# A change to a kernel

A Trainium2 kernel in raw Bass. Each change is traced through the code before it is run; then its result is given, and at the end why.

## The inputs

From the reference program:

~~~python
kernel_name = 'mk_audio_tower_d1_tok_audfeat256_r4_bad35e'
~~~

The reference program's inputs, by name, type and shape:

~~~text
x: float32 [64, 4, 256]
L0_tok_W1: float32 [64, 4]
L0_tok_b1: float32 [64]
L0_tok_W2: float32 [64, 64]
L0_tok_b2: float32 [64]
L0_tok_W3: float32 [64, 4]
L0_tok_b3: float32 [64]
L0_tok_W4: float32 [64, 64]
L0_tok_b4: float32 [64]
L0_attn_Wq: float32 [64, 64]
L0_attn_bq: float32 [64]
L0_attn_Wk: float32 [64, 64]
L0_attn_bk: float32 [64]
L0_attn_Wv: float32 [64, 64]
L0_attn_bv: float32 [64]
L0_attn_Wg: float32 [64, 192]
L0_attn_bg: float32 [192]
L0_attn_input_bias: float32 [64]
L0_attn_norm_scale: float32 [64]
L0_ffn_Wr: float32 [64, 8]
L0_ffn_br: float32 [8]
L0_ffn_W1: float32 [8, 64, 64]
L0_ffn_b1: float32 [8, 64]
L0_ffn_g1: float32 [8, 64]
L0_ffn_be1: float32 [8, 64]
L0_ffn_m1: float32 [8, 64]
L0_ffn_v1: float32 [8, 64]
L0_ffn_W2: float32 [8, 64, 64]
L0_ffn_b2: float32 [8, 64]
L0_ffn_g2: float32 [8, 64]
L0_ffn_be2: float32 [8, 64]
L0_ffn_m2: float32 [8, 64]
L0_ffn_v2: float32 [8, 64]
L0_ffn_Wo: float32 [8, 64, 64]
L0_ffn_bo: float32 [8, 64]
~~~

## The kernel

This version passes the check below. Parts that the changes do not touch are left out, as marked.

~~~python
from contextlib import ExitStack
import concourse.bass as bass
from concourse import mybir
F32 = mybir.dt.float32
ALU = mybir.AluOpType
ACT = mybir.ActivationFunctionType
AX_X = mybir.AxisListType.X
P = 128
D = 64
T = 256
NB = 64
GB = 8
SB = GB // 2
G = NB // GB
PC = SB * T
HC = PC // 2
C = 128
REF = 0.45
E = 8
LN_EXP, LN, EXP_TANH = "natural_log_exp_and_others", "natural_log", "exp_and_others"
EP = E // 2
# ... lines 22 to 24 left out
TOK_EPS, RMS_EPS, BN_EPS = 1e-5, 1e-8, 1e-3
ROWS = ["tok_b1", "tok_b2", "tok_b3", "tok_b4", "bq", "bk", "bv", "bgi", "bgf", "bgo", "input_bias", "norm_scale"]
BN_ROWS = ["b1", "g1", "be1", "m1", "v1", "b2", "g2", "be2", "m2", "v2"]
NM, NV, NBN = 4, len(ROWS), len(BN_ROWS) * EP
SCORE_BANK = (0, 1, 2, 3, 0, 1, 0, 1)
# ... lines 30 to 34 left out
def build(nc, x, tok_W1, tok_b1, tok_W2, tok_b2, tok_W3, tok_b3, tok_W4, tok_b4, Wq, bq, Wk, bk, Wv, bv,
          Wg, bg, input_bias, norm_scale, Wr, br, W1, b1, g1, be1, m1, v1, W2, b2, g2, be2, m2, v2, Wo, bo, out):
    with ExitStack() as ctx:
        def sb(name, shape):
            return ctx.enter_context(nc.sbuf_tensor(name, shape, F32))
        def sem(name):
            return ctx.enter_context(nc.semaphore(name))
        ident = sb("ident", [P, P])
# ... lines 43 to 46 left out
        cols = sb("cols", [P, NV + NBN])
        wac = sb("wac", [4, P])
# ... lines 49 to 57 stand in the diff
        bo_w = sb("bo_w", [E, P])
# ... lines 59 to 64 stand in the diff
        decay_ends = sb("decay_ends", [P, G * GB])
        X = sb("X", [4, GB * T])
        A = sb("A", [P, GB * T])
        CT = sb("CT", [P, PC])
# ... lines 69 to 71 left out
        SQ = sb("SQ", [P, PC])
        XC_IS = sb("XC_IS", [P, PC])
        RS_FS = sb("RS_FS", [P, PC])
        LF_UT = sb("LF_UT", [P, PC])
        LI = sb("LI", [P, PC])
        K_NN = sb("K_NN", [P, PC])
        KZ = sb("KZ", [P, 2, PC])
        Q = sb("Q", [P, PC])
        V = sb("V", [P, PC])
# ... lines 81 to 84 left out
        AT = sb("AT", [P, GB, 3 * C])
        ends = sb("ends", [P, GB])
        lam = sb("lam", [P, GB])
        SQL = sb("SQL", [P, PC])
        RSL = sb("RSL", [P, PC])
# ... lines 90 to 92 left out
        wide_i = ctx.enter_context(nc.sbuf_tensor("wide_i", [1, 1], mybir.dt.int32))
        sel = RSL[:, HC:HC + P]
        vk, m_row, mq = SQL[:, 0:HC], SQL[:, HC:PC], RSL[:, 0:HC]
        mix_rows = SQL[0:NM, 0:P]
        att_rows = SQL[0:NV - NM, 2 * P:3 * P]
# ... lines 98 to 108 stand in the diff
        wx = M[:, 16:32].rearrange("p (t e) -> p t e", t=2)
        wmx, wsm, wrc = M[:, 32:34], M[:, 34:36], M[:, 36:38]
        wt = Q[0:E, 0:T]
# ... lines 112 to 118 stand in the diff
        A3 = A[:, :].rearrange("p (n c) -> p n c", c=T)
        Z3 = Z[:, :].rearrange("p (n c) -> p n c", c=T)
# ... lines 121 to 123 left out
        half = [slice(0, D), slice(D, P)]
        def hs(h):
            return slice(HC * h, HC * h + HC)
        def tc(j):
            return slice(512 * j, 512 * j + 512)
        def rowsof(ap, c=T):
            return ap.rearrange("p (n c) -> p n c", c=c)
        def hh(a, h):
            return HH[:, bass.ds(a * PC + HC * h, HC)]
        def xn2(a, h):
            return XN2[:, bass.ds(a * PC + HC * h, HC)]
# ... lines 135 to 141 left out
        mix_loaded = sem("mix_loaded")
        bn_loaded = sem("bn_loaded")
        att_loaded = sem("att_loaded")
        ffn_loaded = sem("ffn_loaded")
        x_in = sem("x_in")
        w_cleared = sem("w_cleared")
        cleared = sem("cleared")
        id_ready = sem("id_ready")
        mask_ready = sem("mask_ready")
        mats = sem("mats")
        side_ready = sem("side_ready")
        setup_mm = sem("setup_mm")
        setup_out = sem("setup_out")
        derived = sem("derived")
# ... lines 156 to 161 stand in the diff
            "proj_mm", "f_out", "i_out", "k_out", "q_out", "v_out", "o_out", "kz_out",
            "f_abs", "f_exp", "f_log", "lf_out", "li_out", "m_out", "t1_out", "lf2_out", "lg_out",
# ... lines 164 to 166 left out
            "at_mm", "at_out", "ut_mm", "ut_out", "av_mm", "tmp_out", "hr_a", "hr_out", "o_h",
            "sqo_out", "rms_mm", "rms_add", "rr_ln", "rr_out", "y_out", "h2_out",
# ... lines 169 to 175 stand in the diff
                engine.wait_ge(semaphore, count)
        range_min, range_mm, range_all, wide_ready = (sem(n) for n in ("range_min", "range_mm", "range_all", "wide_ready"))
        feat_cleared, hr_cleared = sem("feat_cleared"), sem("hr_cleared")
        rec, bcast_mm = sem("rec"), sem("bcast_mm")
        REC = 7
        ahead = {n: sem("ahead_" + n) for n in ("l1_mm", "h1", "l2_mm", "h2")}
# ... lines 182 to 188 left out
        def plain_pass(engine, turn, prepare=None, again=None):
            engine.wait_ge(wide_ready, 1)
            wide = engine.value_load(wide_i[:, :], min_val=0, max_val=1)
            with engine.If(wide != 0):
                if prepare:
                    prepare()
                with engine.Fori(0, G) as g:
# ... lines 196 to 198 left out
                engine.wait_ge(s["feat_out"], 2 * SB * G)
                if again:
# ... lines 201 to 207 stand in the diff
            engine.dma_start(dst.rearrange("a (t d) -> a t d", t=2),
                             v.rearrange("(a t d) -> a t d", a=n, t=1).to_broadcast([n, 2, D]))\
                .then_inc(loaded, 16)
        block = ctx.enter_context(nc.Block())
        @block.sync
        def _(sp):
            def load_x(g):
                return sp.dma_start(X[:, :].rearrange("d (b l) -> d b l", l=T),
                                    x[bass.ds(g * GB, GB)].rearrange("b d l -> d b l"))
            with nc.allow_non_contiguous_dma(reason="weights of 64 x 4"):
                sp.dma_start(wac[:, 0:D], tok_W1.rearrange("o d -> d o")).then_inc(mix_loaded, 16)
                sp.dma_start(wac[:, D:P], tok_W3.rearrange("o d -> d o")).then_inc(mix_loaded, 16)
            for n, v in (("tok_b1", tok_b1), ("tok_b2", tok_b2), ("tok_b3", tok_b3), ("tok_b4", tok_b4)):
                load_rows(sp, n, v)
            load_x(0).then_inc(x_in, 16)
            sp.wait_ge(mix_loaded, 16 * N_MIX)
            sp.wait_ge(w_cleared, 2)
            for i, w in enumerate((Wg[:, D:2 * D], Wg[:, 0:D], Wk, Wq, Wv, Wg[:, 2 * D:3 * D])):
                for h in range(2):
                    sp.dma_start(wproj[half[h], i, D * h:D * h + D], w).then_inc(att_loaded, 16)
# ... lines 228 to 233 stand in the diff
            sp.wait_ge(wide_ready, 1)
            wide = sp.value_load(wide_i[:, :], min_val=0, max_val=1)
            with sp.If(wide != 0):
                with sp.Fori(0, G) as g:
                    sp.wait_ge(s["ac_mm"], 4 * (g + G))
                    load_x(g).then_inc(x_in, 16)
            ov = out.rearrange("(g s f n) (p r) d -> g s f p n (r d)", g=G, s=2, f=2, n=2, r=2)
            with sp.Fori(0, G) as g:
                for f in range(2):
                    for k in range(2):
                        sp.wait_ge(b["tr_out"], 4 * g + 2 * f + k + 1)
                        sp.dma_start(ov[bass.ds(g, 1), k, f].rearrange("a p n c -> (a p) n c"),
                                     OUTT[f][:, k]).then_inc(stored[f], 16)
            for f in range(2):
                sp.wait_ge(stored[f], 16 * 2 * G)
        @block.gpsimd
        def _(pool):
            nc.gpsimd.memset(w2_raw[:, :], 0.0).then_inc(w_cleared, 1)
            nc.gpsimd.memset(ident[:, :], 0.0).then_inc(id_ready, 1)
            pool.wait_ge(id_ready, 1)
# ... lines 254 to 260 stand in the diff
            nc.gpsimd.memset(M3[:, :, 0:1], 0.0).then_inc(cleared, 1)
            nc.gpsimd.memset(feat[:, :], 0.0).then_inc(cleared, 1)
# ... lines 263 to 265 left out
            pool.wait_ge(mask_ready, 1)
            for c in (0, 2):
# ... lines 268 to 284 stand in the diff
            pool.wait_ge(cleared, 6)
            pool.wait_ge(side_ready, 4)
            def turn(it, att, late, plain=False):
# ... lines 288 to 291 left out
                if att:
# ... lines 293 to 295 left out
                    for k in range(2):
                        nc.gpsimd.tensor_tensor(KZ[:, k, :], K_NN[:, :], side[:, k:k + 1].to_broadcast([P, PC]),
                                                ALU.mult).then_inc(s["kz_out"], 1)
# ... lines 299 to 303 left out
                if att:
# ... lines 305 to 314 left out
                    nc.gpsimd.tensor_tensor(LI[:, :], LI[:, :], NC_[:, :], ALU.add).then_inc(s["ar_out"], 1)
# ... lines 316 to 326 left out
                    nc.gpsimd.tensor_tensor(EO[:, :], EO[:, :], NC_[:, :], ALU.add).then_inc(s["ee_out"], 1)
# ... lines 328 to 335 left out
            with pool.Fori(3, G + 1) as it:
# ... lines 337 to 341 left out
            def clear_feat():
                pool.wait_ge(s["feat_out"], SB * G)
                pool.wait_ge(ahead["h2"], 2 * N_AHEAD)
                nc.gpsimd.memset(feat[:, :], 0.0).then_inc(feat_cleared, 1)
                nc.gpsimd.memset(U3[:, :, 0:1], 0.0).then_inc(feat_cleared, 1)
# ... lines 347 to 360 stand in the diff
            for h in range(2):
                act.dma_start(w2_raw[half[h], D * h:D * h + D], tok_W2).then_inc(mix_loaded, 16)
            act.dma_start(w4_raw.rearrange("o (t d) -> o t d", t=2),
                          tok_W4.rearrange("o (t d) -> o t d", t=1).to_broadcast([D, 2, D])).then_inc(mix_loaded, 16)
            nc.scalar.preload_act_table_set(LN_EXP)
            act.wait_ge(derived, 2)
            def inputs(it, js):
                for i in js:
                    j = JS[i]
                    act.wait_ge(s["ac_mm"], 4 * it + i + 1)
                    nc.scalar.activation(A3[half[0], 2 * j:2 * j + 2, :], rowsof(TB[j][half[0], :]), ACT.Identity,
                                         bias=a_bias[half[0], :]).then_inc(s["a_out"], 1)
                    nc.scalar.activation(A3[half[1], 2 * j:2 * j + 2, ::-1], rowsof(TB[j][half[0], :]), ACT.Identity,
                                         bias=a_bias[half[0], :]).then_inc(s["a_out"], 1)
            def relu(it, k, js):
                for i in js:
                    j = JS[i]
                    act.wait_ge(s["mix_add"], 28 * it + 4 * k + i + 1)
                    nc.scalar.activation(U3[:, 2 * j:2 * j + 2, 1:UW], Z3[:, 2 * j:2 * j + 2, :], ACT.Relu)\
                        .then_inc(s["mix_relu"], 1)
            def last_relu(it, js):
                for i in js:
                    j = JS_LAST[i]
                    act.wait_ge(s["mix_add"], 28 * it + 24 + i + 1)
                    nc.scalar.activation(UF3[half[0], 2 * j:2 * j + 2, 1:T], Z3[half[0], 2 * j:2 * j + 2, 0:T - 1],
                                         ACT.Relu).then_inc(s["uf_out"], 1)
                    nc.scalar.activation(UF3[half[1], 2 * j:2 * j + 2, 0:T - 1],
                                         Z3[half[1], 2 * j:2 * j + 2, T - 2::-1], ACT.Relu).then_inc(s["uf_out"], 1)
            def ahead_step(i, done=0):
                if i < N_AHEAD:
# ... lines 391 to 405 stand in the diff
                last = isinstance(it, int) and it == G
                last_late = isinstance(it, int) and it == G + 1
# ... lines 408 to 534 left out
                if att and not plain:
                    for h in range(2):
                        act.wait_ge(s["ut_mm"], 2 * a + h + 1)
                        nc.scalar.activation(LF_UT[:, hs(h)], QB[h][:, :], ACT.Identity).then_inc(s["ut_out"], 1)
# ... lines 539 to 544 left out
                if att and not plain:
                    act.wait_ge(s["lam_out"], a + 1)
                    for n in range(SB):
                        act.wait_ge(s["av_mm"], SB * a + n + 1)
                        nc.scalar.activation(SQ[:, C * n:C * n + C], QB[n][:, C:2 * C], ACT.Identity,
                                             scale=lam[:, 2 * n:2 * n + 1]).then_inc(s["tmp_out"], 1)
                if att:
                    act.wait_ge(s["ee_out"], a + 1)
                    nc.scalar.activation(EO[:, :], EO[:, :], ACT.Exp, scale=-1.0).then_inc(s["et_out"], 1)
                if mix:
                    for h in range(2):
                        act.wait_ge(s["fin_add"], 2 * it + h + 1)
                        nc.scalar.activation(hh(gm, h), Z[:, hs(h)], ACT.Relu, bias=c_bias).then_inc(s["h1_out"], 1)
# ... lines 558 to 560 left out
            act.wait_ge(setup_out, 5)
            for i, n in enumerate(("v1", "v2")):
# ... lines 563 to 572 stand in the diff
            plain_pass(act, turn, again=ahead_step)
            for t in range(2):
# ... lines 575 to 600 stand in the diff
            for _ in range(N_WARM):
                pe.matmul(QB[0][:, 0:P], ident[:, :], ident[:, :], start=True, stop=True)
            pe.wait_ge(mix_loaded, 16 * N_MIX)
            pe.transpose(TB[0][:, 0:P], w2_raw, ident[:, :]).then_inc(setup_mm, 1)
            pe.transpose(TB[1][:, 0:D], w4_raw, ident[0:D, 0:D]).then_inc(setup_mm, 1)
            pe.transpose(TB[2][:, 0:NM], mix_rows, ident[0:NM, 0:NM]).then_inc(setup_mm, 1)
            pe.wait_ge(setup_out, 3)
            pe.wait_ge(cleared, 6)
            def inputs(it, js):
                for j in js:
                    pe.matmul(TB[j][:, :], wac[:, :], X[:, tc(j)], start=True, stop=True).then_inc(s["ac_mm"], 1)
# ... lines 612 to 630 left out
            def scores(a, bs):
                for bb in bs:
                    k, n = bb // SB, bb % SB
                    bank = QB[SCORE_BANK[bb]]
# ... lines 635 to 645 left out
            def values(a, n):
# ... lines 647 to 650 left out
                for c, w in ((0, T), (1, C)):
                    for k in range(2):
                        mm = pe.matmul(QB[n][half[k], T * c:T * c + w],
                                       LF_UT[:, C * (2 * n + c) + D * k:C * (2 * n + c) + D * k + D],
                                       AT[:, SB * k + n, T * c:T * c + w], start=True, stop=True)
                mm.then_inc(s["av_mm"], 1)
            def final(it, h):
                pe.wait_ge(s["uf_out"], 8 * it + 4 * h + 4)
                for k in range(2):
# ... lines 660 to 680 stand in the diff
                last = isinstance(it, int) and it == G
                last_late = isinstance(it, int) and it == G + 1
                if plain:
                    settle(pe, it, mix, att, late)
                if mix:
                    pe.wait_ge(x_in, 16 * it + 16)
                    after(pe, s["mix_add"], 28 * it)
# ... lines 688 to 767 left out
                if att and not plain:
                    for h in range(2):
                        pe.wait_ge(s["u_out"], 2 * a + h + 1)
                        pe.wait_ge(s["at_out"], GB * a + 6 + h + 1)
                        for c in range(4):
                            mm = pe.transpose(QB[h][:, C * c:C * c + C], V[:, HC * h + C * c:HC * h + C * c + C],
# ... lines 774 to 800 left out
            pe.wait_ge(att_loaded, 16 * N_ATT)
            pe.transpose(QB[2][:, 0:NV - NM], att_rows, ident[0:NV - NM, 0:NV - NM]).then_inc(setup_mm, 1)
            pe.wait_ge(bn_loaded, 16 * N_BN)
            pe.transpose(QB[3][:, 0:NBN], bn_rows, ident[0:NBN, 0:NBN]).then_inc(setup_mm, 1)
            pe.wait_ge(setup_out, 5)
            pe.wait_ge(mats, 9)
            turn(1, True, True, False)
# ... lines 808 to 814 stand in the diff
            pe.transpose(QB[0][0:1, 0:P], wide_f[:, 0:1], ident[:, :]).then_inc(range_mm, 1)
# ... lines 816 to 820 left out
            pe.wait_ge(bn_ready, 8)
            for t in range(2):
                pe.matmul(QB[t][:, 0:E], feat[:, P * t:P * t + P], wr[:, :], start=True, stop=False)
                pe.matmul(QB[t][:, 0:E], ones_row[:, :], br_row[:, :], start=False, stop=True)\
                    .then_inc(b["lg_mm"], 1)
            pe.wait_ge(ahead["h2"], 2 * N_AHEAD)
            for t in range(2):
                pe.wait_ge(b["wb"], t + 1)
                for p in range(EP):
                    mm = pe.matmul(TB[p][:, P * t:P * t + P], wb[:, t, P * p:P * p + P], ident[:, :],
                                   start=True, stop=True)
            mm.then_inc(b["w_mm"], 1)
# ... lines 833 to 896 stand in the diff
                for h in range(2):
                    nc.vector.memset(side[half[h], k:k + 1], float(h == k)).then_inc(side_ready, 1)
            for m, v in ((mean_mat, 1.0 / D), (sum_mat, 1.0)):
                for h in range(2):
                    nc.vector.memset(m[half[h], D * h:D * h + D], v).then_inc(mats, 1)
                    nc.vector.memset(m[half[h], D * (1 - h):D * (1 - h) + D], 0.0).then_inc(mats, 1)
            dve.wait_ge(mats, 8)
            dve.wait_ge(id_ready, 2)
            nc.vector.tensor_tensor(center_mat[:, :], ident[:, :], mean_mat[:, :], ALU.subtract).then_inc(mats, 1)
            for i, (dst, src) in enumerate(((w2T[:, :], TB[0][:, 0:P]), (w4T[:, :], TB[1][:, 0:D]),
                                            (cols[:, 0:NM], TB[2][:, 0:NM]))):
                dve.wait_ge(setup_mm, i + 1)
                nc.vector.tensor_copy(dst, src).then_inc(setup_out, 1)
            dve.wait_ge(setup_out, 3)
            nc.vector.tensor_tensor(a_bias, col("tok_b1"), col("tok_b2"), ALU.add).then_inc(derived, 1)
            nc.vector.scalar_tensor_tensor(out=c_bias, in0=col("tok_b4"), scalar=2.0, in1=col("tok_b3"),
                                           op0=ALU.mult, op1=ALU.add).then_inc(derived, 1)
            dve.wait_ge(cleared, 6)
            dve.wait_ge(mask_ready, 3)
            def add(it, k, js):
                for i, j in enumerate(js):
                    dve.wait_ge(s["mix_mm"], 28 * it + 4 * k + i + 1)
                    nc.vector.tensor_tensor(Z[:, tc(j)], TB[j][:, :], A[:, tc(j)], ALU.add).then_inc(s["mix_add"], 1)
# ... lines 920 to 1099 left out
            nc.vector.tensor_copy(cols[:, NM:NV], QB[2][:, 0:NV - NM]).then_inc(setup_out, 1)
# ... lines 1101 to 1103 left out
            nc.vector.tensor_scalar(neg_bf, col("bgf"), -1.0, None, ALU.mult).then_inc(derived, 1)
            nc.vector.tensor_scalar(bias_i, col("bgi"), col("input_bias"), 0.1, ALU.add, ALU.mult).then_inc(derived, 1)
            nc.vector.tensor_scalar(neg_bo, col("bgo"), -1.0, None, ALU.mult).then_inc(derived, 1)
            nc.vector.tensor_scalar(out_scale, col("norm_scale"), RMS_SCALE ** 0.5, None, ALU.mult)\
# ... lines 1108 to 1111 left out
            for i, (gn, bn, mn) in enumerate((("g1", "b1", "m1"), ("g2", "b2", "m2"))):
                nc.vector.tensor_tensor(bn_s[:, i, :], bn_s[:, i, :], bn_cols(gn), ALU.mult).then_inc(bn_ready, 1)
                nc.vector.tensor_tensor(bn_t[:, i, :], bn_cols(bn), bn_cols(mn), ALU.subtract).then_inc(bn_ready, 1)
            dve.wait_ge(bn_ready, 4)
            nc.vector.tensor_tensor(bn_t[:, :, :], bn_t[:, :, :], bn_s[:, :, :], ALU.mult).then_inc(bn_ready, 1)
# ... lines 1117 to 1123 stand in the diff
                turn(it, True, True, True)
            turn(G, False, True, True)
# ... lines 1126 to 1133 left out
            for t in range(2):
                dve.wait_ge(b["lg_mm"], t + 1)
                nc.vector.tensor_reduce(wmx[:, t:t + 1], QB[t][:, 0:E], AX_X, ALU.max).then_inc(b["mx"], 1)
            dve.wait_ge(b["mx"], 2)
            nc.vector.tensor_scalar(wmx, wmx, -1.0, None, ALU.mult).then_inc(b["nmx"], 1)
# ... lines 1139 to 1141 left out
            for t in range(2):
                nc.vector.tensor_scalar(wn[:, t, :], wx[:, t, :], wrc[:, t:t + 1], None, ALU.mult)\
                    .then_inc(b["wn"], 1)
            for t in range(2):
                dve.wait_ge(b["wn"], t + 1)
# ... lines 1147 to 1196 stand in the diff
        "ffn_m1", "ffn_v1", "ffn_W2", "ffn_b2", "ffn_g2", "ffn_be2", "ffn_m2", "ffn_v2", "ffn_Wo", "ffn_bo"]
def kernel(**inputs):
# ... lines 1199 to 1211 left out
~~~

## The check

Each version is built for the chip and then run in the instruction-level simulator with its race detector on. The run must end, and the outputs must be finite and agree with the reference within bounds. A version can fail by a data race, a semaphore race, a deadlock, NaN or inf, wrong values, a read of memory that it has not written, or a refusal by the build. The simulator fills memory that was never written with NaN and refuses most reads of bytes that still belong to an earlier tile. The race detector takes semaphore waits and drains, with what follows from them, as order. Queue order serves between TensorE's matmuls and transposes, except in the row-tile case below; on another engine it does not order a compute instruction's write after an earlier compute instruction's read, whatever the distance. It also counts as data races, when nothing orders them, two engines on one PSUM bank and 32-partition quadrant, reads included; two matmuls from different row tiles of one tiling mode into one bank and quadrant; and two Pool instructions in which different Q7 cores both read or both write the same 16 partitions, the cores being counted from each operand's start partition. A wait on an engine's compute instruction covers its earlier compute instructions. Most reads of SBUF or PSUM bytes last written under another tensor's name are refused, padding included.

## Change 1, to the kernel above

~~~diff
--- before.py
+++ after.py
@@ -49,9 +49,11 @@
         w2T = sb("w2T", [P, P])
         w4T = sb("w4T", [P, D])
         wproj = sb("wproj", [P, 6, P])
-        fw1 = sb("fw1", [P, 2, EP, P])
+        fw1 = sb("fw1", [P, EP, P])
         fw2 = sb("fw2", [P, EP, P])
         fwo = sb("fwo", [P, EP, D])
+        fwo_sw = sb("fwo_sw", [P, EP, D])
+        fwo_t = sb("fwo_t", [P, EP, P])
         wr = sb("wr", [P, E])
         br_row = sb("br_row", [1, E])
         ones_row = sb("ones_row", [1, P])
@@ -59,6 +61,8 @@
         col2 = sb("col2", [P, 8])
         bn_s = sb("bn_s", [P, 2, EP])
         bn_t = sb("bn_t", [P, 2, EP])
+        t2_pos = sb("t2_pos", [P, 2, EP])
+        t2_neg = sb("t2_neg", [P, 2, EP])
         HH = sb("HH", [P, NB // 2 * T])
         XN2 = sb("XN2", [P, NB // 2 * T])
         feat = sb("feat", [P, T])
@@ -98,11 +102,12 @@
         bn_rows = SQL[0:NBN, P:2 * P]
         w2_raw = RSL[:, 0:P]
         w4_raw = RSL[0:D, P:2 * P]
+        g_rows, v_rows = XN2[:, 6 * PC:7 * PC], XN2[:, 7 * PC:8 * PC]
         H1 = [A[:, 0:1024].rearrange("p (s c) -> p s c", s=2), A[:, 1024:2048].rearrange("p (s c) -> p s c", s=2)]
         H2 = [Z[:, 0:1024].rearrange("p (s c) -> p s c", s=2), Z[:, 1024:2048].rearrange("p (s c) -> p s c", s=2)]
         H2_AHEAD = [CT[:, :], Z[:, 1024:2048], U[:, 0:1024], KZ[:, 0, :], KZ[:, 1, :], RS_FS[:, :], Z[:, 0:1024]]
         H2_AHEAD = [v.rearrange("p (s c) -> p s c", s=2) for v in H2_AHEAD]
-        WM = AT[:, 0:4, 0:T]
+        WM = [AT[:, 0:4, 0:T], AT[:, 4:8, 0:T]]
         BOW = LF_UT[:, 0:T]
         wb = K_NN[:, :].rearrange("p (t c) -> p t c", t=2)
         wn = M[:, 0:16].rearrange("p (t e) -> p t e", t=2)
@@ -112,7 +117,8 @@
         R1 = [SQ[:, 0:512], SQ[:, 512:1024]]
         RES = [XC_IS[:, 0:512], XC_IS[:, 512:1024]]
         OUTT = [V[:, 512 * f:512 * f + 512].rearrange("p (s n c) -> p s n c", s=2, n=2) for f in range(2)]
-        TB = [ctx.enter_context(nc.psum_tensor(f"TB{j}", [P, 512], F32)) for j in range(4)]
+        TBALL = ctx.enter_context(nc.psum_tensor("TB", [P, 2048], F32))
+        TB = [TBALL[:, 512 * j:512 * j + 512] for j in range(4)]
         QB = [ctx.enter_context(nc.psum_tensor(f"QB{j}", [P, 512], F32)) for j in range(4)]
         U3 = U[:, :].rearrange("p (n c) -> p n c", c=UW)
         UF3 = UF[:, :].rearrange("p (n c) -> p n c", c=UW)
@@ -156,6 +162,12 @@
         bn_ln = sem("bn_ln")
         bn_rs = sem("bn_rs")
         bn_ready = sem("bn_ready")
+        rows_loaded = sem("rows_loaded")
+        rows_ln = sem("rows_ln")
+        rows_rs = sem("rows_rs")
+        rows_out = sem("rows_out")
+        t2_ready = sem("t2_ready")
+        folded = sem("folded")
         s = {n: sem(n) for n in (
             "ac_mm", "a_out", "c_out", "u0_out", "mix_relu", "mix_mm", "mix_add", "uf_out", "fin_mm", "fin_add", "h1_out",
             "lnc_mm", "sq_out", "xc_out", "var_mm", "rs_ln", "rs_out", "xn_out",
@@ -169,7 +181,7 @@
             "l2c_mm", "sq2_out", "xc2_out", "var2_mm", "rs2_ln", "rs2_out", "xn2_out", "feat_out")}
         b = {n: sem("b_" + n) for n in (
             "lg_mm", "mx", "nmx", "ex", "rc", "wn", "wb", "w_mm", "w_out", "wt_mm", "wt_out", "bo_mm", "bo_out",
-            "l1_mm", "h1", "l2_mm", "h2", "hw", "l3_mm", "res_a", "res", "tr_mm", "tr_out")}
+            "ws_out", "l1_mm", "h1", "l2_mm", "h2", "hw", "l3_mm", "res_a", "res", "tr_mm", "tr_out")}
         stored = [sem("b_stored0"), sem("b_stored1")]
         def after(engine, semaphore, count):
             if not isinstance(count, int) or count > 0:
@@ -201,7 +213,7 @@
                     for i in range(N_AHEAD + 1):
                         again(i, N_AHEAD)
         N_AHEAD = 2 * EP - 1
-        N_MIX, N_ATT, N_FFN, N_BN = NM + 5, 18, 11, len(BN_ROWS)
+        N_MIX, N_ATT, N_FFN, N_BN = NM + 5, 18, 13, len(BN_ROWS)
         def load_rows(engine, name, v):
             i, n = ROWS.index(name), 3 if v is bg else 1
             dst, loaded = (mix_rows[i:i + n, :], mix_loaded) if i < NM else (att_rows[i - NM:i - NM + n, :], att_loaded)
@@ -228,6 +240,11 @@
             for n, v in (("bq", bq), ("bk", bk), ("bv", bv), ("bgi", bg), ("input_bias", input_bias),
                          ("norm_scale", norm_scale)):
                 load_rows(sp, n, v)
+            for dst, vs in ((v_rows, (v1, v2)), (g_rows, (g1, g2))):
+                for i, v in enumerate(vs):
+                    sp.dma_start(dst[:, 512 * i:512 * i + 512],
+                                 v.rearrange("(a e) h -> a (e h)", a=1).to_broadcast([P, E * D]))\
+                        .then_inc(rows_loaded, 16)
             with sp.Fori(1, G) as g:
                 sp.wait_ge(s["ac_mm"], 4 * g)
                 load_x(g).then_inc(x_in, 16)
@@ -254,7 +271,6 @@
             nc.gpsimd.affine_select(out=ident[:, :], in_=ident[:, :], compare_op=ALU.not_equal, fill=1.0, base=0,
                                     pattern=[[-1, P]], channel_multiplier=1).then_inc(id_ready, 1)
             nc.gpsimd.memset(wproj[:, :, :], 0.0).then_inc(w_cleared, 1)
-            nc.gpsimd.memset(fw1[:, :, :, :], 0.0).then_inc(w_cleared, 1)
             nc.gpsimd.memset(fw2[:, :, :], 0.0).then_inc(w_cleared, 1)
             nc.gpsimd.memset(U3[:, :, 0:1], 0.0).then_inc(cleared, 1)
             nc.gpsimd.memset(UF[:, :], 0.0).then_inc(cleared, 1)
@@ -268,17 +284,18 @@
                 v = causal[:, C * c:C * c + C]
                 nc.gpsimd.affine_select(out=v, in_=v, compare_op=ALU.is_ge, fill=0.0, base=0,
                                         pattern=[[1, C]], channel_multiplier=-1).then_inc(mask_ready, 1)
-            pool.wait_ge(w_cleared, 4)
+            pool.wait_ge(w_cleared, 3)
             for i, v in enumerate((b1, g1, be1, m1, v1, b2, g2, be2, m2, v2)):
                 pool.dma_start(bn_rows[i * EP:(i + 1) * EP, :],
                                v.rearrange("(p e) h -> p (e h)", e=2)).then_inc(bn_loaded, 16)
             w2v = W2.rearrange("(p two) h k -> two h p k", two=2)
             wov = Wo.rearrange("(p two) h d -> two h p d", two=2)
             for h in range(2):
-                pool.dma_start(fw1[half[h], h, :, :].rearrange("d p (e h) -> d (p e) h", e=2),
+                pool.dma_start(fw1[half[h], :, :].rearrange("d p (e h) -> d (p e) h", e=2),
                                W1.rearrange("e d h -> d e h")).then_inc(ffn_loaded, 16)
                 pool.dma_start(fw2[half[h], :, D * h:D * h + D], w2v[h]).then_inc(ffn_loaded, 16)
                 pool.dma_start(fwo[half[h], :, :], wov[h]).then_inc(ffn_loaded, 16)
+                pool.dma_start(fwo_sw[half[1 - h], :, :], wov[h]).then_inc(ffn_loaded, 16)
                 pool.dma_start(wr[half[h], :], Wr).then_inc(ffn_loaded, 16)
                 pool.dma_start(bo_w[:, D * h:D * h + D], bo).then_inc(ffn_loaded, 16)
             pool.dma_start(br_row[:, :], br.rearrange("(a e) -> a e", a=1)).then_inc(ffn_loaded, 16)
@@ -347,14 +364,10 @@
                 pool.wait_ge(feat_cleared, 2)
             plain_pass(pool, plain_turn, clear_feat)
             pool.wait_ge(b["bo_out"], 1)
-            def residual(g):
-                for f in range(2):
-                    after(pool, b["res"], 2 * g - 1 + f)
-                    nc.gpsimd.tensor_tensor(rowsof(R1[f]), rowsof(hh(g, f)),
-                                            BOW.unsqueeze(1).to_broadcast([P, 2, T]), ALU.add).then_inc(b["res_a"], 1)
-            residual(0)
-            with pool.Fori(1, G) as g:
-                residual(g)
+            for F in range(2 * G):
+                after(pool, b["res"], F - 1)
+                nc.gpsimd.tensor_tensor(rowsof(R1[F % 2]), rowsof(HH[:, HC * F:HC * F + HC]),
+                                        BOW.unsqueeze(1).to_broadcast([P, 2, T]), ALU.add).then_inc(b["res_a"], 1)
         @block.scalar
         def _(act):
             act.wait_ge(w_cleared, 1)
@@ -391,15 +404,13 @@
                     for k in range(2):
                         act.wait_ge(ahead["l1_mm"], 2 * (done + i) + k + 1)
                         nc.scalar.activation(H1[i % 2][:, k, :], TB[k][:, :], ACT.Relu,
-                                             bias=bn_t[:, 0, i % EP:i % EP + 1],
-                                             scale=bn_s[:, 0, i % EP:i % EP + 1]).then_inc(ahead["h1"], 1)
+                                             bias=bn_t[:, 0, i % EP:i % EP + 1]).then_inc(ahead["h1"], 1)
                 if i > 0:
                     j = i - 1
                     for k in range(2):
                         act.wait_ge(ahead["l2_mm"], 2 * (done + j) + k + 1)
                         nc.scalar.activation(H2_AHEAD[j][:, k, :], TB[2 + k][:, :], ACT.Relu,
-                                             bias=bn_t[:, 1, j % EP:j % EP + 1],
-                                             scale=bn_s[:, 1, j % EP:j % EP + 1]).then_inc(ahead["h2"], 1)
+                                             bias=t2_pos[:, k, j % EP:j % EP + 1]).then_inc(ahead["h2"], 1)
             def turn(it, mix, att, late, plain=False):
                 a, l = it - 1, it - 2
                 gm, ga, gl = (it - G, a - G, l - G) if plain else (it, a, l)
@@ -563,10 +574,14 @@
                 nc.scalar.activation(bn_s[:, i, :], bn_cols(n), ACT.Ln, bias=BN_EPS).then_inc(bn_ln, 1)
             act.wait_ge(bn_ln, 2)
             nc.scalar.activation(bn_s[:, :, :], bn_s[:, :, :], ACT.Exp, scale=-0.5).then_inc(bn_rs, 1)
+            act.wait_ge(rows_loaded, 64)
+            nc.scalar.activation(v_rows, v_rows, ACT.Ln, bias=BN_EPS).then_inc(rows_ln, 1)
+            act.wait_ge(rows_ln, 1)
+            nc.scalar.activation(v_rows, v_rows, ACT.Exp, scale=-0.5).then_inc(rows_rs, 1)
             turn(2, True, True, True)
             with act.Fori(3, G) as it:
                 turn(it, True, True, True)
-            act.wait_ge(bn_ready, 7)
+            act.wait_ge(t2_ready, 5)
             turn(G, False, True, True)
             turn(G + 1, False, False, True)
             ahead_step(7)
@@ -575,26 +590,14 @@
                 act.wait_ge(b["nmx"], 1)
                 nc.scalar.activation(wx[:, t, :], QB[t][:, 0:E], ACT.Exp, bias=wmx[:, t:t + 1],
                                      accum_out=wsm[:, t:t + 1]).then_inc(b["ex"], 1)
-            def h1(g, t):
+            act.wait_ge(b["w_out"], 1)
+            nc.scalar.activation(WM[1][half[0], :, :], WM[0][half[1], :, :], ACT.Identity).then_inc(b["ws_out"], 1)
+            for t in range(N_AHEAD, 2 * EP * G):
+                i = t - N_AHEAD
                 for k in range(2):
-                    act.wait_ge(b["l1_mm"], 16 * g + 2 * t + k + 1)
-                    count = 1 + 2 * N_AHEAD if isinstance(g, int) and k == 0 else 1
-                    nc.scalar.activation(H1[t % 2][:, k, :], TB[k][:, :], ACT.Relu, bias=bn_t[:, 0, t % EP:t % EP + 1],
-                                         scale=bn_s[:, 0, t % EP:t % EP + 1]).then_inc(b["h1"], count)
-            def h2(g, t):
-                for k in range(2):
-                    act.wait_ge(b["l2_mm"], 16 * g + 2 * t + k + 1)
-                    nc.scalar.activation(H2[t % 2][:, k, :], TB[2 + k][:, :], ACT.Relu,
-                                         bias=bn_t[:, 1, t % EP:t % EP + 1],
-                                         scale=bn_s[:, 1, t % EP:t % EP + 1]).then_inc(b["h2"], 1)
-            def experts(g):
-                for t in range(2 * EP):
-                    h1(g, t)
-                    h2(g, t - 1)
-            h1(0, N_AHEAD)
-            with act.Fori(1, G) as g:
-                experts(g)
-            h2(G - 1, 2 * EP - 1)
+                    act.wait_ge(b["l1_mm"], 2 * i + k + 1)
+                    nc.scalar.activation(H1[t % 2][:, k, :], TB[k][:, :], ACT.Relu,
+                                         bias=bn_t[:, 0, t % EP:t % EP + 1]).then_inc(b["h1"], 1)
         @block.tensor
         def _(pe):
             pe.wait_ge(id_ready, 2)
@@ -660,21 +663,26 @@
                     n = SB * k + 2 * h
                     mm = pe.matmul(TB[h][half[k], :], w4T[:, :], UF3[:, n:n + 2, 0:T], start=True, stop=True)
                 mm.then_inc(s["fin_mm"], 1)
+            def experts_in(t, banks, done):
+                for k in range(2):
+                    c = HC * (t // EP)
+                    pe.matmul(banks[k][:, :], fw1[half[k], t % EP, :], XN2[half[k], c:c + HC], start=True, stop=True)\
+                        .then_inc(done, 1)
+            def experts_mid(t, banks, done):
+                for k in range(2):
+                    for e in range(2):
+                        mm = pe.matmul(banks[k][half[e ^ k], :], fw2[half[e], t % EP, D * e:D * e + D],
+                                       H1[t % 2][half[e], k, :], start=True, stop=True)
+                    mm.then_inc(done, 1)
             def ahead_step(i, done=0):
-                for k in range(2):
-                    if i < N_AHEAD:
-                        if done + i > 0:
-                            pe.wait_ge(ahead["h1"], 2 * (done + i))
-                        pe.matmul(TB[k][:, :], fw1[:, k, i % EP, :], xn2(0, i // EP), start=True, stop=True)\
-                            .then_inc(ahead["l1_mm"], 1)
-                for k in range(2):
-                    if i > 0:
-                        j = i - 1
-                        pe.wait_ge(ahead["h1"], 2 * (done + j) + k + 1)
-                        if done + j > 0:
-                            pe.wait_ge(ahead["h2"], 2 * (done + j))
-                        pe.matmul(TB[2 + k][:, :], fw2[:, j % EP, :], H1[j % 2][:, k, :], start=True, stop=True)\
-                            .then_inc(ahead["l2_mm"], 1)
+                if i < N_AHEAD:
+                    after(pe, ahead["h1"], 2 * (done + i))
+                    experts_in(i, TB[0:2], ahead["l1_mm"])
+                if i > 0:
+                    j = i - 1
+                    pe.wait_ge(ahead["h1"], 2 * (done + j) + 2)
+                    after(pe, ahead["h2"], 2 * (done + j))
+                    experts_mid(j, TB[2:4], ahead["l2_mm"])
             def turn(it, mix, att, late, plain=False):
                 a, l = it - 1, it - 2
                 gm, ga, gl = (it - G, a - G, l - G) if plain else (it, a, l)
@@ -808,7 +816,7 @@
             turn(2, True, True, True)
             with pe.Fori(3, G) as it:
                 turn(it, True, True, True)
-            pe.wait_ge(ffn_loaded, 16 * N_FFN)
+            pe.wait_ge(folded, 2)
             turn(G, False, True, True)
             turn(G + 1, False, False, True)
             pe.wait_ge(range_min, 1)
@@ -833,64 +841,57 @@
             for t in range(2):
                 mm = pe.transpose(QB[2][0:E, P * t:P * t + P], wn[:, t, :], ident[:, :])
             mm.then_inc(b["wt_mm"], 1)
-            pe.wait_ge(b["wt_out"], 1)
-            pe.matmul(QB[3][:, 0:T], bo_w[:, :], wt, start=True, stop=True).then_inc(b["bo_mm"], 1)
-            pe.wait_ge(b["w_out"], EP)
-            pe.wait_ge(b["bo_out"], 1)
-            def l1(g, t):
+            pe.wait_ge(b["w_out"], 1)
+            def bias_out():
+                pe.wait_ge(b["wt_out"], 1)
+                pe.wait_ge(folded, 3)
+                pe.matmul(QB[3][:, 0:T], bo_w[:, :], wt, start=True, stop=False)
+                for p in range(EP):
+                    mm = pe.matmul(QB[3][:, 0:T], fwo_t[:, p, :], WM[0][:, p, :], start=False, stop=(p == EP - 1))
+                mm.then_inc(b["bo_mm"], 1)
+            def l1(t):
+                i = t - N_AHEAD
+                after(pe, b["h1"], 2 * i)
+                experts_in(t, TB[0:2], b["l1_mm"])
+            def l2(t):
+                i = t - N_AHEAD
+                pe.wait_ge(b["h1"], 2 * i + 2)
+                pe.wait_ge(b["hw"], 2 * t - 2)
+                experts_mid(t, (TB[2:4], QB[2:4])[t % 2], b["l2_mm"])
+            def l3(t):
+                F, p = t // EP, t % EP
+                if p == 0:
+                    after(pe, b["res"], F)
+                pe.wait_ge(b["hw"], 2 * t + 2)
+                src = H2_AHEAD[t] if t < N_AHEAD else H2[t % 2]
                 for k in range(2):
-                    if not isinstance(g, int):
-                        pe.wait_ge(b["h1"], 16 * g + 2 * t)
-                    count = 1 + 2 * N_AHEAD if isinstance(g, int) and k == 0 else 1
-                    pe.matmul(TB[k][:, :], fw1[:, k, t % EP, :], xn2(g, t // EP), start=True, stop=True)\
-                        .then_inc(b["l1_mm"], count)
-            def l2(g, t):
-                for k in range(2):
-                    pe.wait_ge(b["h1"], 16 * g + 2 * t + k + 1)
-                    pe.wait_ge(b["h2"], 16 * g + 2 * t)
-                    pe.matmul(TB[2 + k][:, :], fw2[:, t % EP, :], H1[t % 2][:, k, :], start=True, stop=True)\
-                        .then_inc(b["l2_mm"], 1)
-            def l3(g, t):
-                f, p = t // EP % 2, t % EP
-                if p == 0:
-                    after(pe, b["res"], 2 * g - 1 + f)
-                pe.wait_ge(b["hw"], 16 * g + 2 * t + 2)
-                src = H2_AHEAD[t] if isinstance(g, int) and g == 0 and t < N_AHEAD else H2[t % 2]
-                for k in range(2):
-                    mm = pe.matmul(QB[f][half[k], :], fwo[:, p, :], src[:, k, :],
+                    mm = pe.matmul(QB[0][half[k], :], (fwo, fwo_sw)[k][:, p, :], src[:, k, :],
                                    start=(p == 0), stop=(p == EP - 1))
                 if p == EP - 1:
                     mm.then_inc(b["l3_mm"], 1)
-                return mm
-            def turn_out(g, f):
-                pe.wait_ge(b["res"], 2 * g + f + 1)
-                after(pe, b["tr_out"], 4 * g - 2 + 2 * f)
+            def turn_out(F):
+                pe.wait_ge(b["res"], F + 1)
+                after(pe, b["tr_out"], 2 * F)
                 for n in range(2):
                     for r in range(2):
-                        mm = pe.transpose(QB[2 + f][:, P * (2 * n + r):P * (2 * n + r) + P],
-                                          RES[f][:, T * n + r:T * n + T:2], ident[:, :])
+                        mm = pe.transpose(QB[1][:, P * (2 * n + r):P * (2 * n + r) + P],
+                                          RES[F % 2][:, T * n + r:T * n + T:2], ident[:, :])
                 mm.then_inc(b["tr_mm"], 1)
-            def experts(g):
-                for t in range(2 * EP):
-                    l1(g, t)
-                    l2(g, t - 1)
-                    l3(g, t - 2)
-                    if t == 3:
-                        turn_out(g - 1, 1)
-                    if t == EP + 3:
-                        turn_out(g, 0)
-            l1(0, N_AHEAD)
-            l3(0, 0).then_inc(b["l2_mm"], 2 * N_AHEAD)
-            l3(0, 1).then_inc(b["h2"], 2 * N_AHEAD)
-            for t in range(2, 2 * EP - 2):
-                l3(0, t)
-            turn_out(0, 0)
-            with pe.Fori(1, G) as g:
-                experts(g)
-            l2(G - 1, 2 * EP - 1)
-            l3(G - 1, 2 * EP - 2)
-            l3(G - 1, 2 * EP - 1)
-            turn_out(G - 1, 1)
+            N_T = 2 * EP * G
+            l1(N_AHEAD)
+            bias_out()
+            for t in range(N_AHEAD - 1):
+                l3(t)
+            turn_out(0)
+            for t in range(N_AHEAD + 1, N_T + 2):
+                if t < N_T:
+                    l1(t)
+                if t - 1 < N_T:
+                    l2(t - 1)
+                l3(t - 2)
+                if t % EP == 3:
+                    turn_out((t - 2) // EP - 1)
+            turn_out(2 * G - 1)
         @block.vector
         def _(dve):
             for k in range(2):
@@ -1117,7 +1118,24 @@
             dve.wait_ge(bn_ready, 5)
             for i, ben in enumerate(("be1", "be2")):
                 nc.vector.tensor_tensor(bn_t[:, i, :], bn_t[:, i, :], bn_cols(ben), ALU.add).then_inc(bn_ready, 1)
+            dve.wait_ge(bn_ready, 7)
+            for e in range(2):
+                for k in range(2):
+                    nc.vector.tensor_copy(t2_pos[half[e ^ k], k, :], bn_t[half[e], 1, :]).then_inc(t2_ready, 1)
+            dve.wait_ge(t2_ready, 4)
+            nc.vector.tensor_scalar(t2_neg[:, :, :], t2_pos[:, :, :], -1.0, None, ALU.mult).then_inc(t2_ready, 1)
             dve.wait_ge(ffn_loaded, 16 * N_FFN)
+            dve.wait_ge(rows_rs, 1)
+            nc.vector.tensor_tensor(v_rows, v_rows, g_rows, ALU.mult).then_inc(rows_out, 1)
+            dve.wait_ge(rows_out, 1)
+            for i, w in enumerate((fw1, fw2)):
+                w = w[:, :, :].rearrange("q p c -> q (p c)")
+                nc.vector.tensor_tensor(w, w, v_rows[:, 512 * i:512 * i + 512], ALU.mult).then_inc(folded, 1)
+            for p in range(EP):
+                mm = nc.vector.tensor_scalar(fwo_t[:, p, :].rearrange("q (t d) -> q t d", t=2),
+                                             fwo[:, p, :].unsqueeze(1).to_broadcast([P, 2, D]),
+                                             bn_t[:, 1, p:p + 1], None, ALU.mult)
+            mm.then_inc(folded, 1)
             nc.vector.tensor_scalar(wr[:, :], wr[:, :], 1.0 / NB, None, ALU.mult).then_inc(bn_ready, 1)
             turn(2, True, True, True)
             with dve.Fori(3, G) as it:
@@ -1147,50 +1165,56 @@
                 nc.vector.tensor_copy(wb[:, t, :].rearrange("p (e c) -> p e c", c=D),
                                       wn[:, t, :].unsqueeze(2).to_broadcast([P, E, D])).then_inc(b["wb"], 1)
             dve.wait_ge(b["w_mm"], 1)
-            for p in range(EP):
-                nc.vector.tensor_copy(WM[:, p, :], TB[p][:, 0:T]).then_inc(b["w_out"], 1)
+            nc.vector.tensor_copy(WM[0], TBALL[:, :].rearrange("p (m c) -> p m c", c=512)[:, :, 0:T])\
+                .then_inc(b["w_out"], 1)
             dve.wait_ge(b["wt_mm"], 1)
             nc.vector.tensor_copy(wt, QB[2][0:E, 0:T]).then_inc(b["wt_out"], 1)
-            dve.wait_ge(b["bo_mm"], 1)
-            nc.vector.tensor_copy(BOW, QB[3][:, 0:T]).then_inc(b["bo_out"], 1)
-            def weigh(g, t):
-                run_ahead = isinstance(g, int) and g == 0 and t < N_AHEAD
+            dve.wait_ge(b["w_out"], 1)
+            nc.vector.tensor_copy(WM[1][half[1], :, :], WM[0][half[0], :, :]).then_inc(b["ws_out"], 1)
+            dve.wait_ge(b["ws_out"], 2)
+            def weigh(t):
+                if t >= N_AHEAD:
+                    bank, v, op = (TB[2:4], QB[2:4])[t % 2], H2[t % 2], ALU.max
+                else:
+                    bank, v, op = None, H2_AHEAD[t], ALU.add
                 for k in range(2):
-                    if run_ahead:
+                    if t < N_AHEAD:
                         dve.wait_ge(ahead["h2"], 2 * t + k + 1)
                     else:
-                        dve.wait_ge(b["h2"], 16 * g + 2 * t + k + 1)
-                    v = rowsof((H2_AHEAD[t] if run_ahead else H2[t % 2])[:, k, :])
-                    nc.vector.tensor_tensor(v, v, WM[:, t % EP, :].unsqueeze(1).to_broadcast([P, 2, T]), ALU.mult)\
-                        .then_inc(b["hw"], 1)
-            def finish(g, f):
-                dve.wait_ge(b["l3_mm"], 2 * g + f + 1)
-                dve.wait_ge(b["res_a"], 2 * g + f + 1)
-                after(dve, b["tr_mm"], 2 * g - 1 + f)
-                nc.vector.tensor_tensor(RES[f], QB[f][:, :], R1[f], ALU.add).then_inc(b["res"], 1)
-            def token_major(g, f):
-                dve.wait_ge(b["tr_mm"], 2 * g + f + 1)
-                dve.wait_ge(stored[f], 32 * g)
+                        dve.wait_ge(b["l2_mm"], 2 * (t - N_AHEAD) + k + 1)
+                    nc.vector.scalar_tensor_tensor(out=rowsof(v[:, k, :]), in0=rowsof(bank[k] if bank else v[:, k, :]),
+                                                   scalar=t2_neg[:, k, t % EP:t % EP + 1],
+                                                   in1=WM[k][:, t % EP, :].unsqueeze(1).to_broadcast([P, 2, T]),
+                                                   op0=op, op1=ALU.mult).then_inc(b["hw"], 1)
+            def finish(F):
+                dve.wait_ge(b["l3_mm"], F + 1)
+                dve.wait_ge(b["res_a"], F + 1)
+                after(dve, b["tr_mm"], F - 1)
+                nc.vector.tensor_tensor(RES[F % 2], QB[0][:, :], R1[F % 2], ALU.add).then_inc(b["res"], 1)
+            def token_major(F):
+                dve.wait_ge(b["tr_mm"], F + 1)
+                after(dve, stored[F % 2], 32 * (F // 2))
                 for k in range(2):
-                    nc.vector.tensor_copy(OUTT[f][:, k].rearrange("p n (r d) -> p (n r) d", r=2),
-                                          QB[2 + f][:, :].rearrange("p (m k d) -> p m k d", k=2, d=D)[:, :, k, :])\
+                    nc.vector.tensor_copy(OUTT[F % 2][:, k].rearrange("p n (r d) -> p (n r) d", r=2),
+                                          QB[1][:, :].rearrange("p (m k d) -> p m k d", k=2, d=D)[:, :, k, :])\
                         .then_inc(b["tr_out"], 1)
-            def experts(g, first=False):
-                for t in range(2 * EP):
-                    weigh(g, t)
-                    if t == 1 and not first:
-                        finish(g - 1, 1)
-                    if t == 3 and not first:
-                        token_major(g - 1, 1)
-                    if t == EP + 1:
-                        finish(g, 0)
-                    if t == EP + 3:
-                        token_major(g, 0)
-            experts(0, True)
-            with dve.Fori(1, G) as g:
-                experts(g)
-            finish(G - 1, 1)
-            token_major(G - 1, 1)
+            for t in range(2 * EP):
+                weigh(t)
+                if t == 1:
+                    dve.wait_ge(b["bo_mm"], 1)
+                    nc.vector.tensor_copy(BOW, QB[3][:, 0:T]).then_inc(b["bo_out"], 1)
+                if t == EP:
+                    finish(0)
+                if t == EP + 2:
+                    token_major(0)
+            for t in range(2 * EP, 2 * EP * G):
+                weigh(t)
+                if t % EP == 0:
+                    finish(t // EP - 1)
+                if t % EP == 2:
+                    token_major(t // EP - 1)
+            finish(2 * G - 1)
+            token_major(2 * G - 1)
 _INS = ["x", "tok_W1", "tok_b1", "tok_W2", "tok_b2", "tok_W3", "tok_b3", "tok_W4", "tok_b4",
         "attn_Wq", "attn_bq", "attn_Wk", "attn_bk", "attn_Wv", "attn_bv", "attn_Wg", "attn_bg",
         "attn_input_bias", "attn_norm_scale", "ffn_Wr", "ffn_br", "ffn_W1", "ffn_b1", "ffn_g1", "ffn_be1",
~~~

### Trace

1. Hunks in order.
 - Buffers: `fw1` drops to [P, EP, P]; `fwo_sw`, `fwo_t`, `t2_pos`, `t2_neg` are new.
 - `g_rows, v_rows` are views of XN2 columns 6144 to 8191; `WM` becomes two AT views; `TB` becomes four slices of one 2048-column `TBALL`.
 - Semaphores: `rows_*`, `t2_ready`, `folded`, `b["ws_out"]` are new; N_FFN goes from 11 to 13.
 - SP: four broadcast row loads.
 - Pool: the `fw1` memset goes, the `w_cleared` wait becomes 3, `fwo_sw` loads are added, residuals are unrolled.
 - ACT: scales go; rsqrt of the rows, a `WM[1]` half copy and an unrolled h1 loop come in.
 - PE: half-array experts, two l2 bank pairs, `bias_out`, QB[0] for l3, QB[1] for output transposes.
 - DVE: folding, one `WM[0]` copy from `TBALL` and a `WM[1]` half copy, `weigh` from PSUM, an unrolled tail.

2. Space: `fw1` gives back 2048 bytes; `fwo_sw` takes 1024, `fwo_t` 2048, and the t2 pair 64. Net growth is 1088 bytes per partition, and the total cannot be formed. PSUM stays at eight banks.

3. Setup counts. `w_cleared` now has w2_raw, wproj and fw2, which is 3; SP's wait of 2 still ends at wproj. Each half issues six FFN loads, and `br_row` makes 13. Without its memset, is `fw1` fully written? `fw1[half[h], :, :]` receives 8 × 64 = 512 columns in each half, so every byte has a writer before DVE's `ffn_loaded` wait.

4. Folding. `v.rearrange("(a e) h -> a (e h)", a=1)` puts column 64e+h in each half of `v_rows`. `fw1` column 128p+64e+h is expert 2p+e, the same index. `fw2` has expert 2p+e's outputs at 128p+64e, so v2 and g2 match; its off blocks were zeroed and stay zero. ACT waits 64 = four DMAs, then Ln, `rows_ln`, Exp, `rows_rs`. DVE waits `rows_rs`, multiplies, waits `rows_out`, then folds. This sits before turn 2, while group 6 of XN2 is due around turn 8. Its writer is in left-out lines; the printed engines pass through `folded` before turn G.

5. Could this setup hang? DVE needs `rows_rs` before its turn 2; ACT produces it after `setup_out` 5, before ACT's turn 2. The Pool DMAs precede Pool's turns. No cycle.

6. Biases. `t2_pos[half[e ^ k], k, :]` copies `bn_t[half[e], 1, :]` after `bn_ready` 7; four copies, then a negation, make `t2_ready` 5. ACT waits 5, and DVE's first `weigh` waits `ahead["h2"]`, which follows that. A new read in `weigh` of `t2_neg` is therefore ordered. `folded` reaches 3; PE takes 2 before the ahead work and 3 before `bias_out`.

7. Algebra. relu(x+t) = max(x, −t) + t. For t ≥ 7 DVE makes max(x, −t)·w; for ahead tiles, (relu − t)·w, the same quantity. The missing t·w·Wo comes from `fwo_t`, which is `fwo` times `bn_t[:, 1, p:p+1]`, duplicated into both column halves and summed onto bo in QB[3]. For k=1, expert e sits in half e^1. `fwo_sw[half[1 - h]]` and the swapped `WM[1]` halves agree, the latter with `ws_out` 2 awaited. Values match.

8. Row tiles. `experts_in` sends rows 0–63 to TB[0] and rows 64–127 to TB[1]: different banks. `experts_mid`, k=0: row tile 0 to lower partitions, row tile 64 to upper; k=1 the reverse in another bank. A given bank quadrant always sees the same row tile in this mode. Does `start=True` of e=1 clear e=0's bits? The Trainium skill on PSUM puts the zero region at bank × written quadrants, so the halves are independent. The single increment on e=1 covers e=0; the TensorE page says matmuls complete in program order.

9. Bank reuse. l1(7) follows `w_out` ≥ 1, the DVE read of all TBALL. The PSUM operand of that copy spans four banks, which the advanced-details page permits. l2(7) uses QB[2:4] and waits `hw` ≥ 12, hence weigh(5), issued after the BOW copy of QB[3] and the `wt` copy of QB[2]. l2(8) uses TB[2:4] with `hw` ≥ 14. l2(9) returns to QB[2:4] with `hw` ≥ 16, covering weigh(7)'s reads. In general 2t−2 covers weigh(t−2). ACT reads only TB[0:2]; l1(t) waits h1 ≥ 2(t−7).

10. H2 overwrites. weigh(7) writes Z[1024:2048], which is also `H2_AHEAD[1]`; its wait on l2(7) covers l3(1). weigh(8) writes Z[0:1024], which is `H2_AHEAD[6]`; l3(6) issues after l2(7) and before l2(8). Later, l3(t−2) is in iteration t and l2(t) in t+1. H1[t%2] is protected likewise: l2(t−2) precedes l1(t+0)? Iteration t−1 holds l2(t−2), iteration t holds l1(t), so yes.

11. First trips for deadlock. PE: l1(7), bias_out, l3(0..5), turn_out(0). DVE: weigh(0), weigh(1), BOW, weigh(2..4), finish(0). l3(3) needs hw 8, already issued; l3(4) needs res 1 and hw 10. finish(0) needs res_a 1, after `bo_out`. turn_out(0) follows l3(5), and token_major(0) follows weigh(6). Next, l1(8), l2(7), weigh(7): no circle.

12. Middle and last. PE t=11: l1(11), l2(10), l3(9), turn_out(1); DVE does weigh(10), then token_major(1). finish(1) after weigh(8) needs l3(7), at PE t=9. At t=63 turn_out(14); t=64 does l2(63), l3(62); t=65 does l3(63); then turn_out(15). DVE ends with finish(15), token_major(15). `tr_out` reaches 32; SP's greatest wait is 4·7+2+1+1 = 32.

13. Output buffers. finish(F) waits `tr_mm` F−1 before RES[F%2]; l3 at p=0 waits `res` F before QB[0]; Pool waits `res` F−1 before R1. token_major waits `stored` 32·(F//2), two DMAs per F. turn_out(F) waits `tr_out` 2F before QB[1].

14. Operand legality. `weigh` has one PSUM tensor at most; its SBUF inputs start at partition 0. `rowsof(bank[k])` calls rearrange on a bare QB tensor where other lines slice first. The Bass form `tensor.rearrange` suggests it is accepted; a small doubt remains about the build.

15. No fault stands. The riskiest new access is DVE reading TB[2:4] and QB[2:4] in `weigh` beside PE's alternating writes, closed by `pe.wait_ge(b["hw"], 2 * t - 2)`. The forecast is a pass, with residual doubt over the bare QB handle and the left-out XN2 writer.

Verdict before the run: it passes the check (chance of passing: 83 in 100).

### Result

The version passed the check. It also gave the right result on a Trainium2 chip.

## Why change 1 passed

A near version failed with a data race:

~~~text
PsumBankConflict: PSUM bank conflict (core 0): Activation READ(TB) and the earlier DVE READ(TB) both use PSUM bank 0, partitions 0-31, and nothing orders them: the earlier instruction is DVE instruction #832 and engine Activation is only synchronized with DVE instructions through #831.
Prior Instruction I-5674 : DVE TensorCopy wait:S[b_w_mm]>=1 out=[dt.float32@AT_set:[[3072, 128], [384, 4], [1, 256]]] in=[dt.float32@TB_set:[[2048, 128], [512, 4], [1, 256]]]  update:S[b_w_out]++1
[cut]
~~~

From that version to this one:

~~~diff
--- before.py
+++ after.py
@@ -591,9 +591,6 @@
                 nc.scalar.activation(wx[:, t, :], QB[t][:, 0:E], ACT.Exp, bias=wmx[:, t:t + 1],
                                      accum_out=wsm[:, t:t + 1]).then_inc(b["ex"], 1)
-            act.wait_ge(b["w_mm"], 1)
-            for e in range(2):
-                nc.scalar.activation(WM[1][half[1 - e], :, :],
-                                     TBALL[half[e], :].rearrange("p (m c) -> p m c", c=512)[:, :, 0:T],
-                                     ACT.Identity).then_inc(b["ws_out"], 1)
+            act.wait_ge(b["w_out"], 1)
+            nc.scalar.activation(WM[1][half[0], :, :], WM[0][half[1], :, :], ACT.Identity).then_inc(b["ws_out"], 1)
             for t in range(N_AHEAD, 2 * EP * G):
                 i = t - N_AHEAD
@@ -846,5 +843,4 @@
             mm.then_inc(b["wt_mm"], 1)
             pe.wait_ge(b["w_out"], 1)
-            pe.wait_ge(b["ws_out"], 2)
             def bias_out():
                 pe.wait_ge(b["wt_out"], 1)
@@ -861,6 +857,5 @@
                 i = t - N_AHEAD
                 pe.wait_ge(b["h1"], 2 * i + 2)
-                if i > 1:
-                    pe.wait_ge(b["hw"], 2 * t - 2)
+                pe.wait_ge(b["hw"], 2 * t - 2)
                 experts_mid(t, (TB[2:4], QB[2:4])[t % 2], b["l2_mm"])
             def l3(t):
@@ -888,5 +883,5 @@
             for t in range(N_AHEAD - 1):
                 l3(t)
-            pe.wait_ge(b["bo_out"], 1)
+            turn_out(0)
             for t in range(N_AHEAD + 1, N_T + 2):
                 if t < N_T:
@@ -1176,4 +1171,5 @@
             nc.vector.tensor_copy(wt, QB[2][0:E, 0:T]).then_inc(b["wt_out"], 1)
             dve.wait_ge(b["w_out"], 1)
+            nc.vector.tensor_copy(WM[1][half[1], :, :], WM[0][half[0], :, :]).then_inc(b["ws_out"], 1)
             dve.wait_ge(b["ws_out"], 2)
             def weigh(t):
~~~

The tightest place is the hand-over of the expert weights out of `TBALL`. DVE's `tensor_copy(WM[0], TBALL...)` reads banks 0 to 3 of all partitions after `dve.wait_ge(b["w_mm"], 1)`. In the near version ACT read the same `TBALL` halves behind `act.wait_ge(b["w_mm"], 1)` alone, so both readers were released by one event and neither waited for the other.

The message names the DVE side: a TensorCopy from TB into AT that waits on `b_w_mm` and increments `b_w_out`. Activation was synchronized only through #831, one short of #832. The ACT instruction is cut; it is likely the `e = 0` copy, which covers partitions 0-31.

The rule stands in the check and the message. The Trainium skill's PSUM page supports it: on trn2, a ScalarE read with a VectorE read of one bank and quadrant raises an error, with wrong data.

Here `act.wait_ge(b["w_out"], 1)` orders ACT after the DVE copy, and ACT reads `WM[0][half[1], :, :]` in SBUF. DVE makes the other half itself, and `dve.wait_ge(b["ws_out"], 2)` joins them. As ACT no longer reads `TBALL` there, PE needs only `pe.wait_ge(b["w_out"], 1)` before `l1` rewrites TB.

The trace in hindsight. The forecast was right. Step 9 covers only the neighbouring hazard: DVE's read of `TBALL` ends before PE rewrites it; step 7 only notes the `ws_out` count. No step says that ACT's new copy reads SBUF behind `w_out`, so the collision the near run shows was never tested.

Step 4 is false in "The printed engines pass through `folded` before turn G": of the printed lines only PE waits on it; ACT waits `t2_ready` 5, and DVE increments `folded`. Step 9's "ACT reads only TB[0:2]" holds for the tail loop; earlier, `ahead_step` reads `TB[2 + k]`. The other counts recount correctly.

The build settles step 14's doubt over the bare QB handle. Step 4's XN2 timing rested on left-out lines; the pass shows no fault there.

To carry over. When one engine's copy out of PSUM is split between two engines, check that a wait orders their accesses to each bank and quadrant, even if both only read, or that the second engine reads the SBUF copy after the first engine's increment.
